# A change to a kernel

A Trainium2 kernel in Tile for eight cores. Each change is traced through the code before it is run; then its result is given, and at the end why.

## The inputs

From the reference program:

~~~python
kernel_name = 'mk_macaron_d1_jaxref_r4_a2a419'
~~~

The reference program's inputs, by name, type and shape, before any split over the cores:

~~~text
L0_attn_x: bfloat16 [4, 2048, 256]
L0_attn_Wq: bfloat16 [256, 256]
L0_attn_bq: bfloat16 [256]
L0_attn_Wk: bfloat16 [256, 256]
L0_attn_bk: bfloat16 [256]
L0_attn_Wv: bfloat16 [256, 256]
L0_attn_bv: bfloat16 [256]
L0_attn_Wo: bfloat16 [256, 256]
L0_attn_bo: bfloat16 [256]
L0_ffn_router_w: bfloat16 [256, 8]
L0_ffn_w1: bfloat16 [256, 1024]
L0_ffn_b1: bfloat16 [1024]
L0_ffn_w2: bfloat16 [1024, 256]
L0_ffn_b2: bfloat16 [256]
~~~

## The kernel

This version passes the check below. Lines that stand in the diff are not repeated here, as marked.

~~~python
import numpy as np
import ml_dtypes
import concourse.bass as bass
import concourse.tile as tile
from concourse import mybir
from concourse.libnrt import PhysicalAddress, logical_to_physical_core_id
from concourse.kernels.custom_comms.operand import get_peer_info
ACT = mybir.ActivationFunctionType
ALU = mybir.AluOpType
AX = mybir.AxisListType
F32 = mybir.dt.float32
BF = mybir.dt.bfloat16
ET = mybir.EngineType
P = 128
D = 256
NH = 16
NT = 8
CT = 4
CW = CT * P
NF = 8
SCALE = 0.25
EPS = 1e-5
GC0 = 0.7978845608028654
GC1 = 0.044715
def input_shard_spec():
    return {"L0_attn_x": (("core_a", "core_b"), "hbm", None)}
def _constants():
    half = 8
    inv = 1.0 / 10000.0 ** (np.arange(half, dtype=np.float32) / half)
    ang = np.outer(np.arange(2048, dtype=np.float32), inv)
    ang = np.concatenate([ang, ang], axis=-1)
    cs = np.concatenate([np.cos(ang), np.sin(ang)], axis=-1).astype(np.float32)
    table = np.zeros((8, 32, 1024), np.float32)
    for r in range(8):
        own = cs[(r % 2) * 1024 : (r % 2 + 1) * 1024]
        own = own.reshape(P, NT, 32).transpose(2, 1, 0).reshape(32, 1024)
        table[r] = own
    ident = np.eye(P, dtype=np.float32).astype(ml_dtypes.bfloat16)
# ... lines 39 to 45 stand in the diff
    for j in range(4):
        for d in range(16):
            sel[32 * j + d, 16 * j + d] = 1.0
        sel[32 * j + 16, 64 + j] = 1.0
    return table.reshape(256, 1024), ident, fold, sel
def _route(arm, dst_rank):
    rank = arm.logical % 8
    base = arm.logical - rank
    phys = logical_to_physical_core_id(base + dst_rank, arm.pa.node_id)
    info = get_peer_info(arm.pa, PhysicalAddress.from_phys(phys, node_id=arm.pa.node_id))
    return info.peer_pid, info.peer_routing_id, info.peer_dma_mask
def kernel(tc, ins, outs):
    nc = tc.nc
    table_np, ident_np, fold_np, sel_np = _constants()
    d_table = nc.inline_tensor(table_np, name="rope_table")
    d_ident = nc.inline_tensor(ident_np, name="ident_bf")
    d_fold = nc.inline_tensor(fold_np, name="fold_bf")
    d_sel = nc.inline_tensor(sel_np, name="sel_f32")
    pid = nc.sync.partition_id()
    x_in = ins["L0_attn_x"][0].rearrange("(p n) d -> p n d", n=NT)
    out_view = outs[0].rearrange("b (h p n) d -> (b h) p n d", h=2, n=NT)
    import contextlib
# ... lines 68 to 96 stand in the diff
        wraw = {}
        for k in ["Wk", "Wq", "Wv", "Wo"]:
# ... lines 99 to 209 stand in the diff
                for i in range(2):
                    for o in range(2):
                        nc.tensor.transpose(ps[:, i, o * P : (o + 1) * P], wraw[k][:, o, i * P : (i + 1) * P], ident[:])
# ... lines 213 to 257 stand in the diff
                    cc.remote_dma(kT[2 + c][:], kT[c][:], remote_sem=recv, pid=peer_pid, routing_id=rid, dma_engine_mask=mask)
# ... lines 259 to 339 stand in the diff
~~~

## The check

Each version is built for the chip and then run in the instruction-level simulator with its race detector on. The run must end, and the outputs must be finite and agree with the reference within bounds. A version can fail by a data race, a semaphore race, a deadlock, NaN or inf, wrong values, a read of memory that it has not written, or a refusal by the build. The simulator fills memory that was never written with NaN and refuses most reads of bytes that still belong to an earlier tile. Tile gives a tile its slot at its first write; tiles of one tag take their slots in the order in which the code first writes them, while other ready work may be reordered; a deadlock over slots is found when the kernel is built. The race detector takes semaphore waits and drains, with what follows from them, as order. Queue order serves between TensorE's matmuls and transposes, except in the row-tile case below; on another engine it does not order a compute instruction's write after an earlier compute instruction's read, whatever the distance. It also counts as data races, when nothing orders them, two engines on one PSUM bank and 32-partition quadrant, reads included; two matmuls from different row tiles of one tiling mode into one bank and quadrant; and two Pool instructions in which different Q7 cores both read or both write the same 16 partitions, the cores being counted from each operand's start partition. A wait on an engine's compute instruction covers its earlier compute instructions. Most reads of SBUF or PSUM bytes last written under another tensor's name are refused, padding included.

## Change 1, to the kernel above

~~~diff
--- before.py
+++ after.py
@@ -39,7 +39,7 @@
     fold = np.zeros((P, P), np.float32)
     for p in range(P):
         for m in range(P):
-            if p // 32 == m // 32 and m % 32 < 16 and (p % 32) % 16 == m % 32:
+            if p // 32 == m // 32 and p % 16 == m % 16:
                 fold[p, m] = 1.0
     fold = fold.astype(ml_dtypes.bfloat16)
     sel = np.zeros((P, 68), np.float32)
@@ -68,29 +68,36 @@
     with contextlib.ExitStack() as es:
         cp = es.enter_context(tc.sbuf_pool(name="const", bufs=1))
         wp = es.enter_context(tc.sbuf_pool(name="work", bufs=2))
-        ptp = es.enter_context(tc.sbuf_pool(name="pt", bufs=4))
-        ps_s = es.enter_context(tc.psum_pool(name="ps_s", bufs=2))
-        ps_a = es.enter_context(tc.psum_pool(name="ps_a", bufs=2))
-        ps_m = es.enter_context(tc.psum_pool(name="ps_m", bufs=2))
+        ptp = es.enter_context(tc.sbuf_pool(name="pt", bufs=6))
+        ps_s = es.enter_context(tc.psum_pool(name="ps_s", bufs=3))
+        ps_a = es.enter_context(tc.psum_pool(name="ps_a", bufs=1))
+        ps_m = es.enter_context(tc.psum_pool(name="ps_m", bufs=1))
         def ctile(shape, dt, name):
             return cp.tile(shape, dt, name=name, tag=name)
         def pmisc(shape, dt, name):
             return ps_m.tile(shape, dt, name=name, tag="misc")
-        xs = []
-        for c in range(2):
-            xt = ctile([P, CT, D], BF, f"x{c}")
-            nc.sync.dma_start(out=xt[:], in_=x_in[:, c * CT : (c + 1) * CT, :])
-            xs.append(xt)
+        def pbig(shape, dt, name):
+            return ps_s.tile(shape, dt, name=name, tag="s")
+        xp = [ctile([P, CT, D], BF, f"x{c}") for c in range(2)]
+        nc.sync.dma_start(out=xp[0][:], in_=x_in[:, 0:CT, :])
         ident = ctile([P, P], BF, "ident")
         nc.scalar.dma_start(out=ident[:], in_=d_ident[:, :])
         w1 = ctile([P, 2, 1024], BF, "w1")
         nc.scalar.dma_start(out=w1[:], in_=ins["L0_ffn_w1"].rearrange("(c p) f -> p c f", p=P))
-        w2 = ctile([P, NF, D], BF, "w2")
-        nc.scalar.dma_start(out=w2[:], in_=ins["L0_ffn_w2"].rearrange("(c p) f -> p c f", p=P))
         rw = ctile([P, 2, 8], BF, "rw")
         nc.sync.dma_start(out=rw[:], in_=ins["L0_ffn_router_w"].rearrange("(c p) f -> p c f", p=P))
         b1r = ctile([NF, P], BF, "b1r")
         nc.sync.dma_start(out=b1r[:], in_=ins["L0_ffn_b1"][:].rearrange("(t p) -> t p", p=P))
+        w2 = ctile([P, NF, D], BF, "w2")
+        nc.scalar.dma_start(out=w2[:], in_=ins["L0_ffn_w2"].rearrange("(c p) f -> p c f", p=P))
+        nc.sync.dma_start(out=xp[1][:], in_=x_in[:, CT:, :])
+        rope = ctile([P, 1024], F32, "rope")
+        for j in range(4):
+            nc.sync.dma_start(out=rope[32 * j : 32 * j + 32, :], in_=d_table[bass.ds(pid * 32, 32), :])
+        fold = ctile([P, P], BF, "fold")
+        nc.sync.dma_start(out=fold[:], in_=d_fold[:, :])
+        sel = ctile([P, 68], F32, "sel")
+        nc.sync.dma_start(out=sel[:], in_=d_sel[:, :])
         rows = ctile([1, 5, D], BF, "rows")
         for i, k in enumerate(["L0_ffn_b2", "L0_attn_bq", "L0_attn_bk", "L0_attn_bv", "L0_attn_bo"]):
             nc.gpsimd.dma_start(out=rows[0:1, i, :], in_=ins[k][:].unsqueeze(0))
@@ -99,111 +106,148 @@
             t = ctile([P, 2, D], BF, f"raw{k}")
             nc.gpsimd.dma_start(out=t[:], in_=ins[f"L0_attn_{k}"].rearrange("(c p) f -> p c f", p=P))
             wraw[k] = t
-        rope = ctile([P, 1024], F32, "rope")
-        for j in range(4):
-            nc.sync.dma_start(out=rope[32 * j : 32 * j + 32, :], in_=d_table[bass.ds(pid * 32, 32), :])
-        fold = ctile([P, P], BF, "fold")
-        nc.sync.dma_start(out=fold[:], in_=d_fold[:, :])
-        sel = ctile([P, 68], F32, "sel")
-        nc.sync.dma_start(out=sel[:], in_=d_sel[:, :])
         ones = ctile([1, CW], BF, "ones")
         nc.vector.memset(ones[:], 1.0)
         nhalf = ctile([P, CT], F32, "nhalf")
         nc.gpsimd.memset(nhalf[:], -0.5)
-        va = []
-        for c in range(4):
-            t = ctile([P, CT, NH, 32], BF, f"va{c}")
-            va.append(t)
+        warm = ctile([P, CW], BF, "warm")
+        nc.vector.memset(warm[:], 0.0)
+        va = [ctile([P, CT, NH, 32], BF, f"va{c}") for c in range(4)]
         for c in range(2):
             nc.gpsimd.memset(va[c][:, :, :, 16:32], 1.0)
         kT = [ctile([P, 4, CW], BF, f"kT{c}") for c in range(4)]
         qT = [ctile([P, 4, CW], BF, f"qT{c}") for c in range(2)]
-        b1ps = pmisc([P, NF], BF, "b1ps")
-        nc.tensor.transpose(b1ps[:], b1r[:], ident[:NF, :NF])
         b1 = ctile([P, NF], F32, "b1")
-        nc.vector.tensor_copy(b1[:], b1ps[:])
-        def layernorm(src, dst, tag):
+        wT = {}
+        bqk = {k: ctile([P, 4], F32, f"P{k}") for k in ("bq", "bk")}
+        bvb = ctile([P, D], F32, "bvb")
+        x1 = [ctile([P, CT, D], F32, f"x1_{c}") for c in range(2)]
+        x2 = ctile([P, NT, D], F32, "x2")
+        part = [ctile([P, CW], F32, f"part{g}") for g in range(4)]
+        recs = ctile([P, 4, NT, 4], F32, "recs")
+        def layernorm(src, dst, n, tag):
             st = wp.tile([P, CT, 6], F32, name=f"st{tag}", tag="st")
             mv = wp.tile([P, CT, 2], F32, name=f"mv{tag}", tag="mv")
             rs = wp.tile([P, CT], F32, name=f"rs{tag}", tag="rs")
-            for t in range(CT):
+            for t in range(n):
                 nc.vector.bn_stats(st[:, t, :], src[:, t, :])
                 nc.vector.bn_aggr(mv[:, t, :], st[:, t, :])
-            nc.gpsimd.tensor_scalar(rs[:], mv[:, :, 1], EPS, None, op0=ALU.add)
-            nc.gpsimd.tensor_tensor(rs[:], rs[:], nhalf[:], op=ALU.pow)
-            for t in range(CT):
+            nc.gpsimd.tensor_scalar(rs[:, :n], mv[:, :n, 1], EPS, None, op0=ALU.add)
+            nc.gpsimd.tensor_tensor(rs[:, :n], rs[:, :n], nhalf[:, :n], op=ALU.pow)
+            for t in range(n):
                 nc.vector.tensor_scalar(
                     dst[:, t, :], src[:, t, :], mv[:, t, 0:1], rs[:, t : t + 1],
                     op0=ALU.subtract, op1=ALU.mult,
                 )
-        def transposed(src, tag):
-            dst = wp.tile([P, 2, CW], BF, name=f"tT{tag}", tag="tT")
-            ps = pmisc([P, 2, CW], BF, f"tp{tag}")
+        def transposed(src, n, tag, split=False):
+            w = n * P
+            dst = wp.tile([P, 2, w], BF, name=f"tT{tag}", tag=f"tT{n}")
+            ps = pmisc([P, 2, w], BF, f"tp{tag}")
             for c in range(2):
-                for t in range(CT):
+                for t in range(n):
                     nc.tensor.transpose(ps[:, c, t * P : (t + 1) * P], src[:, t, c * P : (c + 1) * P], ident[:])
-            nc.vector.tensor_copy(dst[:], ps[:])
+                if split and c == 1:
+                    nc.scalar.copy(dst[:, c, :], ps[:, c, :])
+                elif split:
+                    nc.vector.tensor_copy(dst[:, c, :], ps[:, c, :])
+            if not split:
+                nc.vector.tensor_copy(dst[:], ps[:])
             return dst
-        def router(xnT, tag):
-            lp = pmisc([P, CT, 8], F32, f"lp{tag}")
-            for t in range(CT):
+        def router_mm(xnT, n, tag, lp):
+            for t in range(n):
                 for c in range(2):
                     nc.tensor.matmul(lp[:, t, :], lhsT=xnT[:, c, t * P : (t + 1) * P], rhs=rw[:, c, :],
                                      start=(c == 0), stop=(c == 1))
             m = wp.tile([P, CT, 1], F32, name=f"rm{tag}", tag="rm")
             l = wp.tile([P, CT, 8], F32, name=f"rl{tag}", tag="rl")
+            nc.vector.tensor_reduce(m[:, :n], lp[:, :n], axis=AX.X, op=ALU.max)
+            nc.vector.tensor_tensor(l[:, :n], lp[:, :n], m[:, :n].to_broadcast([P, n, 8]), op=ALU.subtract)
+            return l
+        def router_exp(l, n, tag):
             e = wp.tile([P, CT, 8], F32, name=f"re{tag}", tag="re")
+            nc.scalar.activation(e[:, :n], l[:, :n], ACT.Exp)
+            return e
+        def router_w(e, n, tag):
             z = wp.tile([P, CT, 1], F32, name=f"rz{tag}", tag="rz")
             top = wp.tile([P, CT, 8], F32, name=f"rt{tag}", tag="rt")
             w = wp.tile([P, CT, 1], F32, name=f"rw{tag}", tag="rwt", bufs=4)
-            nc.vector.tensor_reduce(m[:], lp[:], axis=AX.X, op=ALU.max)
-            nc.vector.tensor_tensor(l[:], lp[:], m[:].to_broadcast([P, CT, 8]), op=ALU.subtract)
-            nc.scalar.activation(e[:], l[:], ACT.Exp)
-            nc.vector.tensor_reduce(z[:], e[:], axis=AX.X, op=ALU.add)
-            nc.vector.reciprocal(z[:], z[:])
-            nc.vector.tensor_tensor(e[:], e[:], z[:].to_broadcast([P, CT, 8]), op=ALU.mult)
-            for t in range(CT):
+            nc.vector.tensor_reduce(z[:, :n], e[:, :n], axis=AX.X, op=ALU.add)
+            nc.vector.reciprocal(z[:, :n], z[:, :n])
+            nc.vector.tensor_tensor(e[:, :n], e[:, :n], z[:, :n].to_broadcast([P, n, 8]), op=ALU.mult)
+            for t in range(n):
                 nc.vector.max(top[:, t, :], e[:, t, :])
-            nc.vector.tensor_tensor(z[:], top[:, :, 0:1], top[:, :, 1:2], op=ALU.add)
-            nc.vector.reciprocal(z[:], z[:])
-            nc.vector.tensor_tensor(top[:, :, 0:2], top[:, :, 0:2], z[:].to_broadcast([P, CT, 2]), op=ALU.mult)
-            nc.vector.scalar_tensor_tensor(w[:], top[:, :, 0:1], 0.0, top[:, :, 1:2], op0=ALU.add, op1=ALU.add)
-            nc.vector.tensor_scalar(w[:], w[:], 0.5, None, op0=ALU.mult)
+            nc.vector.tensor_tensor(z[:, :n], top[:, :n, 0:1], top[:, :n, 1:2], op=ALU.add)
+            nc.vector.reciprocal(z[:, :n], z[:, :n])
+            nc.vector.tensor_tensor(top[:, :n, 0:2], top[:, :n, 0:2], z[:, :n].to_broadcast([P, n, 2]), op=ALU.mult)
+            nc.vector.scalar_tensor_tensor(w[:, :n], top[:, :n, 0:1], 0.0, top[:, :n, 1:2], op0=ALU.add, op1=ALU.add)
+            nc.vector.tensor_scalar(w[:, :n], w[:, :n], 0.5, None, op0=ALU.mult)
             return w
-        def ffn(src, dst, tag, direct):
-            xn = wp.tile([P, CT, D], BF, name=f"xn{tag}", tag="xn")
-            layernorm(src, xn, tag)
-            xnT = transposed(xn, tag)
-            hT = wp.tile([P, NF, CW], BF, name=f"hT{tag}", tag="hT")
+        def ffn2_mm(ps, hT, t):
             for f in range(NF):
-                ps = pmisc([P, CW], F32, f"hp{tag}{f}")
-                for c in range(2):
-                    nc.tensor.matmul(ps[:], lhsT=w1[:, c, f * P : (f + 1) * P], rhs=xnT[:, c, :],
-                                     start=(c == 0), stop=(c == 1))
-                if direct:
-                    nc.scalar.activation(hT[:, f, :], ps[:], ACT.Gelu_apprx_tanh, bias=b1[:, f : f + 1])
-                else:
-                    u = wp.tile([P, CW], BF, name=f"gu{tag}{f}", tag="gu")
-                    v = wp.tile([P, CW], BF, name=f"gv{tag}{f}", tag="gv")
-                    th = wp.tile([P, CW], BF, name=f"gt{tag}{f}", tag="gt")
-                    nc.vector.tensor_scalar(u[:], ps[:], b1[:, f : f + 1], None, op0=ALU.add)
-                    nc.vector.tensor_tensor(v[:], u[:], u[:], op=ALU.mult)
-                    nc.vector.tensor_scalar(v[:], v[:], GC1, 1.0, op0=ALU.mult, op1=ALU.add)
-                    nc.vector.tensor_tensor(v[:], v[:], u[:], op=ALU.mult)
-                    nc.scalar.activation(th[:], v[:], ACT.Tanh, scale=GC0)
-                    nc.vector.tensor_scalar(th[:], th[:], 1.0, 0.5, op0=ALU.add, op1=ALU.mult)
-                    nc.vector.tensor_tensor(hT[:, f, :], th[:], u[:], op=ALU.mult)
-            w = router(xnT, tag)
-            for t in range(CT):
-                ps = pmisc([P, D], F32, f"fp{tag}{t}")
-                for f in range(NF):
-                    nc.tensor.matmul(ps[:], lhsT=hT[:, f, t * P : (t + 1) * P], rhs=w2[:, f, :],
-                                     start=(f == 0), stop=False)
-                nc.tensor.matmul(ps[:], lhsT=ones[:, :P], rhs=rows[0:1, 0, :], start=False, stop=True)
-                nc.vector.scalar_tensor_tensor(dst[:, t, :], ps[:], w[:, t, :], src[:, t, :],
-                                               op0=ALU.mult, op1=ALU.add)
-        x1 = [ctile([P, CT, D], F32, f"x1_{c}") for c in range(2)]
-        wT = {}
+                nc.tensor.matmul(ps, lhsT=hT[:, f, t * P : (t + 1) * P], rhs=w2[:, f, :], start=(f == 0), stop=False)
+                if f % 2 == 1:
+                    yield 1
+            nc.tensor.matmul(ps, lhsT=ones[:, :P], rhs=rows[0:1, 0, :], start=False, stop=True)
+        def run(gen):
+            for _ in gen:
+                pass
+        def hidden_direct(xnT, n, tag):
+            w = n * P
+            hT = wp.tile([P, NF, w], BF, name=f"hT{tag}", tag=f"hT{n}", bufs=2 if n == 4 else 1)
+            k = 512 // w
+            for f0 in range(0, NF, 2 * k):
+                ps = pbig([P, 2, k, w], F32, f"hp{tag}{f0}")
+                for a in range(2):
+                    for b in range(k):
+                        f = f0 + a * k + b
+                        for c in range(2):
+                            nc.tensor.matmul(ps[:, a, b, :], lhsT=w1[:, c, f * P : (f + 1) * P], rhs=xnT[:, c, :],
+                                             start=(c == 0), stop=(c == 1))
+                for a in range(2):
+                    for b in range(k):
+                        f = f0 + a * k + b
+                        nc.scalar.activation(hT[:, f, :], ps[:, a, b, :], ACT.Gelu_apprx_tanh, bias=b1[:, f : f + 1])
+            return hT
+        def hidden_tanh(xnT, n, tag, out):
+            w = n * P
+            hT = wp.tile([P, NF, w], BF, name=f"hT{tag}", tag=f"hT{n}", bufs=2 if n == 4 else 1)
+            u = hT
+            k = 512 // w
+            s = 2 * k
+            th = {}
+            def tanh_part(f0):
+                v = wp.tile([P, s, w], BF, name=f"gv{tag}{f0}", tag="gv")
+                uu = u[:, f0 : f0 + s, :]
+                nc.vector.tensor_tensor(v[:], uu, uu, op=ALU.mult)
+                nc.vector.tensor_scalar(v[:], v[:], GC1, 1.0, op0=ALU.mult, op1=ALU.add)
+                nc.vector.tensor_tensor(v[:], v[:], uu, op=ALU.mult)
+                th[f0] = v
+            def finish_part(f0):
+                t = wp.tile([P, s, w], BF, name=f"gt{tag}{f0}", tag="gt")
+                nc.scalar.activation(t[:], th[f0][:], ACT.Tanh, scale=GC0)
+                nc.vector.tensor_scalar(t[:], t[:], 1.0, 0.5, op0=ALU.add, op1=ALU.mult)
+                nc.vector.tensor_tensor(hT[:, f0 : f0 + s, :], t[:], u[:, f0 : f0 + s, :], op=ALU.mult)
+            pend = None
+            for f0 in range(0, NF, k):
+                ps = pmisc([P, k, w], F32, f"hp{tag}{f0}")
+                for b in range(k):
+                    f = f0 + b
+                    for c in range(2):
+                        nc.tensor.matmul(ps[:, b, :], lhsT=w1[:, c, f * P : (f + 1) * P], rhs=xnT[:, c, :],
+                                         start=(c == 0), stop=(c == 1))
+                nc.vector.tensor_tensor(u[:, f0 : f0 + k, :], ps[:],
+                                        b1[:, f0 : f0 + k].unsqueeze(2).to_broadcast([P, k, w]), op=ALU.add)
+                if pend is not None and f0 % s == 0:
+                    finish_part(pend)
+                    pend = None
+                if f0 % s == s - k:
+                    pend = f0 + k - s
+                    tanh_part(pend)
+                yield 99
+            yield 99
+            finish_part(pend)
+            yield 99
+            out.append(hT)
         def prep_weights():
             for k in ["Wk", "Wq", "Wv", "Wo"]:
                 ps = pmisc([P, 2, D], BF, f"wps{k}")
@@ -213,45 +257,64 @@
                 if k in ("Wk", "Wq"):
                     t = ctile([P, 2, NH, 32], BF, f"T{k}")
                     v = ps[:].rearrange("p c (h d) -> p c h d", d=16)
-                    nc.vector.tensor_copy(t[:, :, :, 0:16], v)
-                    nc.vector.tensor_scalar(t[:, :, :, 16:24], v[:, :, :, 8:16], -1.0, None, op0=ALU.mult)
-                    nc.vector.tensor_copy(t[:, :, :, 24:32], v[:, :, :, 0:8])
+                    nc.scalar.copy(t[:, :, :, 0:16], v)
+                    nc.scalar.activation(t[:, :, :, 16:24], v[:, :, :, 8:16], ACT.Copy, scale=-1.0)
+                    nc.scalar.copy(t[:, :, :, 24:32], v[:, :, :, 0:8])
                 else:
                     t = ctile([P, 2, D], BF, f"T{k}")
-                    nc.vector.tensor_copy(t[:], ps[:])
+                    nc.scalar.copy(t[:], ps[:])
                 wT[k] = t
+        def prep_bias():
+            ps = pmisc([P, 8], F32, "bps")
             for i, k in ((1, "bq"), (2, "bk")):
                 t = ctile([1, NH, 32], BF, f"T{k}")
                 v = rows[0:1, i, :].rearrange("p (h d) -> p h d", d=16)
-                nc.vector.tensor_copy(t[:, :, 0:16], v)
-                nc.vector.tensor_scalar(t[:, :, 16:24], v[:, :, 8:16], -1.0, None, op0=ALU.mult)
-                nc.vector.tensor_copy(t[:, :, 24:32], v[:, :, 0:8])
-                wT[k] = t
-        def project(c):
-            xn = wp.tile([P, CT, D], BF, name=f"an{c}", tag="xn")
-            layernorm(x1[c], xn, f"a{c}")
-            xnT = transposed(xn, f"a{c}")
-            for dst, wk, bk in ((kT[c], "Wk", "bk"), (qT[c], "Wq", "bq")):
+                nc.gpsimd.tensor_copy(t[:, :, 0:16], v)
+                nc.gpsimd.tensor_scalar(t[:, :, 16:24], v[:, :, 8:16], -1.0, None, op0=ALU.mult)
+                nc.gpsimd.tensor_copy(t[:, :, 24:32], v[:, :, 0:8])
                 for g in range(4):
-                    ps = pmisc([P, CW], F32, f"pj{wk}{c}{g}")
+                    nc.tensor.matmul(ps[:, 4 * (i - 1) + g : 4 * (i - 1) + g + 1], lhsT=t[0:1, 4 * g : 4 * g + 4, :],
+                                     rhs=ones[0:1, 0:1], start=True, stop=True)
+            nc.scalar.copy(bqk["bq"][:], ps[:, 0:4])
+            nc.scalar.copy(bqk["bk"][:], ps[:, 4:8])
+            ps = pmisc([P, D], F32, "bvps")
+            nc.tensor.matmul(ps[:], lhsT=ones[0:1, :P], rhs=rows[0:1, 3, :], start=True, stop=True)
+            nc.scalar.copy(bvb[:], ps[:])
+        def k_group(c, g, xnT, pool):
+            ps = pool([P, CW], F32, f"pk{c}{g}")
+            for i in range(2):
+                nc.tensor.matmul(ps[:], lhsT=wT["Wk"][:, i, 4 * g : 4 * g + 4, :], rhs=xnT[:, i, :],
+                                 start=(i == 0), stop=(i == 1))
+            nc.vector.scalar_tensor_tensor(kT[c][:, g, :], ps[:], bqk["bk"][:, g : g + 1],
+                                           rope[:, c * CW : (c + 1) * CW], op0=ALU.add, op1=ALU.mult)
+            yield 2
+        def q_group(c, g, xnT, pool):
+            ps = pool([P, CW], F32, f"pq{c}{g}")
+            for i in range(2):
+                nc.tensor.matmul(ps[:], lhsT=wT["Wq"][:, i, 4 * g : 4 * g + 4, :], rhs=xnT[:, i, :],
+                                 start=(i == 0), stop=(i == 1))
+            r = wp.tile([P, CW], BF, name=f"rp{c}{g}", tag="rp")
+            nc.vector.scalar_tensor_tensor(r[:], ps[:], bqk["bq"][:, g : g + 1],
+                                           rope[:, c * CW : (c + 1) * CW], op0=ALU.add, op1=ALU.mult)
+            yield 99
+            ps = pool([P, CW], F32, f"pf{c}{g}")
+            nc.tensor.matmul(ps[:], lhsT=fold[:], rhs=r[:], start=True, stop=True)
+            nc.vector.tensor_copy(qT[c][:, g, :], ps[:])
+            yield 1
+        def v_proj(c, xnT, pool):
+            for t0 in range(0, CT, 2):
+                ps = pool([P, 2, D], F32, f"pv{c}{t0}")
+                for b in range(2):
+                    t = t0 + b
                     for i in range(2):
-                        nc.tensor.matmul(ps[:], lhsT=wT[wk][:, i, 4 * g : 4 * g + 4, :], rhs=xnT[:, i, :],
-                                         start=(i == 0), stop=False)
-                    nc.tensor.matmul(ps[:], lhsT=wT[bk][0:1, 4 * g : 4 * g + 4, :], rhs=ones[:], start=False, stop=True)
-                    r = wp.tile([P, CW], BF, name=f"rp{wk}{c}{g}", tag="rp")
-                    nc.vector.tensor_tensor(r[:], ps[:], rope[:, c * CW : (c + 1) * CW], op=ALU.mult)
-                    ps2 = pmisc([P, CW], F32, f"pf{wk}{c}{g}")
-                    nc.tensor.matmul(ps2[:], lhsT=fold[:], rhs=r[:], start=True, stop=True)
-                    nc.vector.tensor_copy(dst[:, g, :], ps2[:])
-            for t in range(CT):
-                ps = pmisc([P, D], F32, f"pv{c}{t}")
-                for i in range(2):
-                    nc.tensor.matmul(ps[:], lhsT=xnT[:, i, t * P : (t + 1) * P], rhs=wT["Wv"][:, i, :],
-                                     start=(i == 0), stop=False)
-                nc.tensor.matmul(ps[:], lhsT=ones[:, :P], rhs=rows[0:1, 3, :], start=False, stop=True)
-                nc.vector.tensor_copy(va[c][:, t, :, 0:16], ps[:].rearrange("p (h d) -> p h d", d=16))
+                        nc.tensor.matmul(ps[:, b, :], lhsT=xnT[:, i, t * P : (t + 1) * P], rhs=wT["Wv"][:, i, :],
+                                         start=(i == 0), stop=(i == 1))
+                    nc.vector.tensor_tensor(va[c][:, t, :, 0:16], ps[:, b, :].rearrange("p (h d) -> p h d", d=16),
+                                            bvb[:].rearrange("p (h d) -> p h d", d=16), op=ALU.add)
+                yield 2
         def exchange(c):
-            with tc.collective(replica_groups=[list(range(8))], shared_outs=[kT[2 + c][:], va[2 + c][:]], sems=1, alternate_barrier_sems=True) as cc:
+            with tc.collective(replica_groups=[list(range(8))], shared_outs=[kT[2 + c][:], va[2 + c][:]], sems=1,
+                               alternate_barrier_sems=True) as cc:
                 (recv,) = cc.sems
                 for arm in tc.SwitchCoreId([ET.Pool], n=128):
                     peer_pid, rid, mask = _route(arm, (arm.logical % 8) ^ 1)
@@ -259,81 +322,246 @@
                     cc.remote_dma(va[2 + c][:], va[c][:], remote_sem=recv, pid=peer_pid, routing_id=rid, dma_engine_mask=mask)
                     n = 2 * bin(mask).count("1")
                     cc.wait_inc(recv, n, acquire=[kT[2 + c][:], va[2 + c][:]])
-        def attend(qb, g, kts, acc, name):
-            for i, kt in enumerate(kts):
-                kc, kk = divmod(kt, CT)
-                for jp in range(2):
-                    s = ps_s.tile([P, 2, CW], F32, name=f"s{name}_{i}_{jp}", tag="s")
-                    for jj in range(2):
-                        j = 2 * jp + jj
-                        nc.tensor.matmul(s[:, jj, :], lhsT=kT[kc][32 * j : 32 * j + 32, g, kk * P : (kk + 1) * P],
-                                         rhs=qT[qb][32 * j : 32 * j + 32, g, :], start=True, stop=True,
-                                         tile_position=(32 * j, 0))
-                    pt = ptp.tile([P, 2, CW], BF, name=f"p{name}_{i}_{jp}", tag="pt")
-                    nc.scalar.activation(pt[:], s[:], ACT.Exp, scale=SCALE)
-                    for jj in range(2):
-                        j = 2 * jp + jj
-                        nc.tensor.matmul(acc[32 * j : 32 * j + 32, :], lhsT=va[kc][:, kk, 4 * g + j, :],
-                                         rhs=pt[:, jj, :], start=(i == 0), stop=(i == len(kts) - 1),
-                                         tile_position=(0, 32 * j))
-        def normalize(fin, ctx, g, name):
-            ps = pmisc([P, CT, 68], F32, f"nz{name}")
-            for t in range(CT):
-                nc.tensor.matmul(ps[:, t, :], lhsT=fin[:, t * P : (t + 1) * P], rhs=sel[:], start=True, stop=True)
-            rec = wp.tile([P, CT, 4, 1], F32, name=f"rec{name}", tag="rec")
-            nc.vector.reciprocal(rec[:], ps[:, :, 64:68].unsqueeze(3))
-            nc.vector.tensor_tensor(
-                ctx[:, :, g * 64 : (g + 1) * 64].rearrange("p t (j d) -> p t j d", d=16),
-                ps[:, :, 0:64].rearrange("p t (j d) -> p t j d", d=16),
-                rec[:].to_broadcast([P, CT, 4, 16]), op=ALU.mult)
-        x2 = [ctile([P, CT, D], F32, f"x2_{c}") for c in range(2)]
-        yb = [ctile([P, CT, D], BF, f"y_{c}") for c in range(2)]
-        rbuf = [ctile([P, 7, CT, D], BF, f"rbuf{c}") for c in range(2)]
-        def out_proj(c, ctx):
-            cT = transposed(ctx, f"c{c}")
-            for t in range(CT):
-                ps = pmisc([P, D], F32, f"po{c}{t}")
-                for i in range(2):
-                    nc.tensor.matmul(ps[:], lhsT=cT[:, i, t * P : (t + 1) * P], rhs=wT["Wo"][:, i, :],
-                                     start=(i == 0), stop=False)
-                nc.tensor.matmul(ps[:], lhsT=ones[:, :P], rhs=rows[0:1, 4, :], start=False, stop=True)
-                nc.vector.tensor_tensor(x2[c][:, t, :], ps[:], x1[c][:, t, :], op=ALU.add)
-        def gather(c):
-            with tc.collective(replica_groups=[list(range(8))], shared_outs=[rbuf[c][:]], sems=1, alternate_barrier_sems=True) as cc:
+        def gather(y, rbuf, t0, n):
+            with tc.collective(replica_groups=[list(range(8))], shared_outs=[rbuf[:]], sems=1,
+                               alternate_barrier_sems=True) as cc:
                 (recv,) = cc.sems
                 for arm in tc.SwitchCoreId([ET.Pool, ET.SP], n=128):
                     rank = arm.logical % 8
                     if rank == 0:
                         total = 0
-                        phys0 = logical_to_physical_core_id(arm.logical, arm.pa.node_id)
                         for r in range(1, 8):
                             src = PhysicalAddress.from_phys(
                                 logical_to_physical_core_id(arm.logical + r, arm.pa.node_id), node_id=arm.pa.node_id)
                             total += bin(get_peer_info(src, arm.pa).peer_dma_mask).count("1")
                         cc.wait_entry_barrier(synchronizes=[])
-                        cc.wait_inc(recv, total, acquire=[rbuf[c][:]])
-                        nc.sync.dma_start(out=out_view[0][:, c * CT : (c + 1) * CT, :], in_=yb[c][:])
+                        cc.wait_inc(recv, total, acquire=[rbuf[:]])
+                        nc.sync.dma_start(out=out_view[0][:, t0 : t0 + n, :], in_=y[:])
                         for r in range(1, 8):
-                            nc.sync.dma_start(out=out_view[r][:, c * CT : (c + 1) * CT, :], in_=rbuf[c][:, r - 1])
+                            nc.sync.dma_start(out=out_view[r][:, t0 : t0 + n, :], in_=rbuf[:, r - 1])
                     else:
                         peer_pid, rid, mask = _route(arm, 0)
-                        cc.remote_dma(rbuf[c][:, rank - 1], yb[c][:], remote_sem=recv, pid=peer_pid, routing_id=rid,
+                        cc.remote_dma(rbuf[:, rank - 1], y[:], remote_sem=recv, pid=peer_pid, routing_id=rid,
                                       dma_engine_mask=mask)
-        ffn(xs[0], x1[0], "f0", True)
-        prep_weights()
-        project(0)
-        exchange(0)
-        ffn(xs[1], x1[1], "f1", True)
-        project(1)
-        exchange(1)
-        for qb in range(2):
-            ctx = wp.tile([P, CT, D], BF, name=f"ctx{qb}", tag="ctx")
+        def mk_batches():
+            out = []
+            def seg(name, q0, n, kts, partial):
+                m = 512 // n
+                for g in range(4):
+                    for i in range(0, len(kts), m):
+                        out.append(dict(seg=name, q0=q0, n=n, g=g, kts=kts[i : i + m], first=i == 0,
+                                        last=i + m >= len(kts), partial=partial))
+            seg(0, 0, 512, list(range(0, 4)), 0)
+            seg(1, 0, 512, list(range(8, 12)), 1)
+            seg(2, 0, 512, list(range(4, 8)) + list(range(12, 16)), 2)
+            seg(3, 512, 256, list(range(16)), None)
+            seg(4, 768, 128, list(range(16)), None)
+            seg(5, 896, 128, list(range(16)), None)
+            for k, b in enumerate(out):
+                b["id"] = k
+            return out
+        batches = mk_batches()
+        acc_now = [None]
+        def emit_qk(b):
+            n, g = b["n"], b["g"]
+            tiles = [pbig([P, 2, CW], F32, f"s{b['id']}_{x}") for x in range(2)]
+            for m, kt in enumerate(b["kts"]):
+                kc, kk = divmod(kt, CT)
+                for j in range(4):
+                    nc.tensor.matmul(tiles[j // 2][:, j % 2, m * n : (m + 1) * n],
+                                     lhsT=kT[kc][32 * j : 32 * j + 32, g, kk * P : (kk + 1) * P],
+                                     rhs=qT[b["q0"] // CW][32 * j : 32 * j + 32, g, b["q0"] % CW : b["q0"] % CW + n],
+                                     start=True, stop=True, tile_position=(32 * j, 0))
+            b["s"] = tiles
+        def emit_exp(b):
+            b["p"] = []
+            for x in range(2):
+                pt = ptp.tile([P, 2, CW], BF, name=f"p{b['id']}_{x}", tag="pt")
+                nc.scalar.activation(pt[:], b["s"][x][:], ACT.Exp, scale=SCALE)
+                b["p"].append(pt)
+        def emit_pv(b):
+            n, g = b["n"], b["g"]
+            if b["first"]:
+                acc_now[0] = ps_a.tile([P, CW], F32, name=f"acc{b['id']}", tag="acc")
+            acc = acc_now[0]
+            for m, kt in enumerate(b["kts"]):
+                kc, kk = divmod(kt, CT)
+                for j in range(4):
+                    nc.tensor.matmul(acc[32 * j : 32 * j + 32, :n], lhsT=va[kc][:, kk, 4 * g + j, :],
+                                     rhs=b["p"][j // 2][:, j % 2, m * n : (m + 1) * n],
+                                     start=(b["first"] and m == 0), stop=(b["last"] and m == len(b["kts"]) - 1),
+                                     tile_position=(0, 32 * j))
+            if not b["last"]:
+                return None
+            with tc.high_priority():
+                if b["partial"] == 0:
+                    nc.vector.tensor_copy(part[g][:], acc[:])
+                    return None
+                if b["partial"] == 1:
+                    nc.vector.tensor_tensor(part[g][:], acc[:], part[g][:], op=ALU.add)
+                    return None
+                fin = wp.tile([P, CW], F32, name=f"fin{b['id']}", tag="fin", bufs=4)
+                if b["partial"] == 2:
+                    nc.vector.tensor_tensor(fin[:], acc[:], part[g][:], op=ALU.add)
+                else:
+                    nc.vector.tensor_copy(fin[:, :n], acc[:, :n])
+                return fin
+        ctx_of = {}
+        def norm_gen(fin, t0, n, g, name):
+            if g == 0:
+                ctx_of[t0] = wp.tile([P, n, D], BF, name=f"ctx{name}", tag=f"ctx{n}", bufs=1)
+            ctx = ctx_of[t0]
+            yield 99
+            ps = pmisc([P, n, 68], F32, f"nz{name}{g}")
+            for t in range(n):
+                nc.tensor.matmul(ps[:, t, :], lhsT=fin[:, t * P : (t + 1) * P], rhs=sel[:], start=True, stop=True)
+            rec = recs[:, g, t0 : t0 + n, :]
+            nc.vector.reciprocal(rec, ps[:, :, 64:68])
+            nc.vector.tensor_tensor(
+                ctx[:, :, g * 64 : (g + 1) * 64].rearrange("p t (j d) -> p t j d", d=16),
+                ps[:, :, 0:64].rearrange("p t (j d) -> p t j d", d=16),
+                rec.unsqueeze(3).to_broadcast([P, n, 4, 16]), op=ALU.mult)
+            yield 99
+        def finish_gen(t0, n, direct, rbuf):
+            tag = f"q{t0}"
+            ctx = ctx_of[t0]
+            cT = transposed(ctx, n, f"c{tag}")
+            yield 99
+            for a in range(0, n, 2):
+                k = min(2, n - a)
+                ps = pmisc([P, k, D], F32, f"po{tag}{a}")
+                for b in range(k):
+                    t = a + b
+                    for i in range(2):
+                        nc.tensor.matmul(ps[:, b, :], lhsT=cT[:, i, t * P : (t + 1) * P], rhs=wT["Wo"][:, i, :],
+                                         start=(i == 0), stop=False)
+                    nc.tensor.matmul(ps[:, b, :], lhsT=ones[:, :P], rhs=rows[0:1, 4, :], start=False, stop=True)
+                T = t0 + a
+                nc.vector.tensor_tensor(x2[:, T : T + k, :], ps[:], x1[T // CT][:, T % CT : T % CT + k, :], op=ALU.add)
+                yield 99
+            src = x2[:, t0 : t0 + n, :]
+            xn = wp.tile([P, n, D], BF, name=f"xn{tag}", tag=f"xn{n}", bufs=2 if n == 4 else 1)
+            layernorm(src, xn, n, tag)
+            yield 99
+            yield 99
+            if n > 2:
+                yield 99
+            xnT = transposed(xn, n, tag)
+            yield 99
+            lp = pmisc([P, CT, 8], F32, f"lp{tag}")
+            l = router_mm(xnT, n, tag, lp)
+            yield 99
+            e = router_exp(l, n, tag)
+            w = router_w(e, n, tag)
+            if direct:
+                hT = hidden_direct(xnT, n, tag)
+            else:
+                o = []
+                yield from hidden_tanh(xnT, n, tag, o)
+                hT = o[0]
+            y = wp.tile([P, n, D], BF, name=f"y{tag}", tag=f"y{tag}", bufs=1)
+            for t in range(n):
+                ps = pmisc([P, D], F32, f"fp{tag}{t}")
+                yield from ffn2_mm(ps[:], hT, t)
+                nc.vector.scalar_tensor_tensor(y[:, t, :], ps[:], w[:, t, :], x2[:, t0 + t, :],
+                                               op0=ALU.mult, op1=ALU.add)
+                yield 99
+            gather(y, rbuf, t0, n)
+        def start_gen(an):
+            for g in (1, 2, 3):
+                yield from k_group(0, g, an, pmisc)
+                if g == 1:
+                    yield from q_group(0, 1, an, pmisc)
+            exchange(0)
+            yield from q_group(0, 2, an, pmisc)
+            yield from q_group(0, 3, an, pmisc)
+        def chunk1_gen(hT, w):
+            for t0 in range(0, CT, 2):
+                ps = pmisc([P, 2, D], F32, f"fpB{t0}")
+                for b in range(2):
+                    yield from ffn2_mm(ps[:, b, :], hT, t0 + b)
+                for b in range(2):
+                    nc.vector.scalar_tensor_tensor(x1[1][:, t0 + b, :], ps[:, b, :], w[:, t0 + b, :], xp[1][:, t0 + b, :],
+                                                   op0=ALU.mult, op1=ALU.add)
+                yield 99
+            xn = wp.tile([P, CT, D], BF, name="anB", tag="xn4")
+            layernorm(x1[1], xn, CT, "aB")
+            yield 99
+            yield 99
+            yield 99
+            an = transposed(xn, CT, "aB")
+            yield 99
             for g in range(4):
-                acc = ps_a.tile([P, CW], F32, name=f"acc{qb}{g}", tag="acc")
-                attend(qb, g, list(range(16)), acc, f"{qb}{g}")
-                fin = wp.tile([P, CW], F32, name=f"fin{qb}{g}", tag="fin")
-                nc.vector.tensor_copy(fin[:], acc[:])
-                normalize(fin, ctx, g, f"{qb}{g}")
-            out_proj(qb, ctx)
-            ffn(x2[qb], yb[qb], f"g{qb}", qb == 1)
-            gather(qb)
+                yield from k_group(1, g, an, pmisc)
+            yield from v_proj(1, an, pmisc)
+            exchange(1)
+            for g in range(4):
+                yield from q_group(1, g, an, pmisc)
+        rbufs = {t0: ctile([P, 7, n, D], BF, f"rbuf{t0}") for t0, n in ((0, 4), (4, 2), (6, 1), (7, 1))}
+        with tc.manual_schedule(engines={ET.PE, ET.Activation}):
+            wps = pbig([P, 2, CW], F32, "warmps")
+            for i in range(8):
+                nc.tensor.matmul(wps[:, i % 2, :], lhsT=warm[:, :P], rhs=warm[:], start=True, stop=True)
+            b1ps = pmisc([P, NF], BF, "b1ps")
+            nc.tensor.transpose(b1ps[:], b1r[:], ident[:NF, :NF])
+            nc.vector.tensor_copy(b1[:], b1ps[:])
+            xn = wp.tile([P, CT, D], BF, name="xnA", tag="xn4")
+            layernorm(xp[0], xn, CT, "A")
+            xnT = transposed(xn, CT, "A", split=True)
+            lp = pmisc([P, CT, 8], F32, "lpA")
+            l = router_mm(xnT, CT, "A", lp)
+            hA = hidden_direct(xnT, CT, "A")
+            xnB = wp.tile([P, CT, D], BF, name="xnB", tag="xn4")
+            layernorm(xp[1], xnB, CT, "B")
+            e = router_exp(l, CT, "A")
+            w = router_w(e, CT, "A")
+            ps = pbig([P, CT, D], F32, "fpA")
+            for t in range(CT):
+                run(ffn2_mm(ps[:, t, :], hA, t))
+                nc.vector.scalar_tensor_tensor(x1[0][:, t, :], ps[:, t, :], w[:, t, :], xp[0][:, t, :],
+                                               op0=ALU.mult, op1=ALU.add)
+            xn = wp.tile([P, CT, D], BF, name="anA", tag="anA", bufs=1)
+            layernorm(x1[0], xn, CT, "aA")
+            xnTB = transposed(xnB, CT, "B")
+            lp = pmisc([P, CT, 8], F32, "lpB")
+            l = router_mm(xnTB, CT, "B", lp)
+            hB = hidden_direct(xnTB, CT, "B")
+            eB = router_exp(l, CT, "B")
+            prep_weights()
+            prep_bias()
+            an = transposed(xn, CT, "aA", split=True)
+            run(k_group(0, 0, an, pmisc))
+            run(q_group(0, 0, an, pmisc))
+            run(v_proj(0, an, pbig))
+            wB = router_w(eB, CT, "B")
+            queue = [start_gen(an), chunk1_gen(hB, wB)]
+            def pump(budget):
+                while queue and budget > 0:
+                    try:
+                        budget -= next(queue[0])
+                    except StopIteration:
+                        queue.pop(0)
+            seg_t = {2: (0, 4), 3: (4, 2), 4: (6, 1), 5: (7, 1)}
+            norms = []
+            emit_qk(batches[0])
+            for k, b in enumerate(batches):
+                emit_exp(b)
+                if k + 1 < len(batches):
+                    emit_qk(batches[k + 1])
+                fin = emit_pv(b)
+                if fin is not None:
+                    t0, n = seg_t[b["seg"]]
+                    norms.append(norm_gen(fin, t0, n, b["g"], f"n{t0}"))
+                    if b["g"] == 3:
+                        def late(t0=t0, n=n, direct=(t0 == 7)):
+                            for _ in range(3):
+                                yield 99
+                            yield from finish_gen(t0, n, direct, rbufs[t0])
+                        queue.append(late())
+                if norms and next(norms[0], None) is None:
+                    norms.pop(0)
+                pump(3 if k < 32 else 2)
+            for g in norms:
+                run(g)
+            while queue:
+                pump(1000)
~~~

### Trace

Step 1. Hunks in order.
- `fold`: columns 16..31 of each 32-group become copies of columns 0..15.
- Pools: `pt` 6 buffers, `ps_s` 3, `ps_a` 1, `ps_m` 1. `pbig` uses `ps_s` tag "s"; `pmisc` keeps tag "misc".
- Loads are reordered; `warm`, `bvb`, `bqk`, `part` and `recs` are new, and `x2` becomes one tile.
- `layernorm`, `transposed` and the router take `n`. Hidden layers are split into direct and tanh forms. `ffn2_mm` is a generator.
- Weight preparation moves to ScalarE; the bq and bk biases go through `bps`. K is no longer folded.
- Attention becomes 128 batches; `finish_gen`, `start_gen` and `chunk1_gen` are interleaved by `pump`, `norm_gen` by `next(norms[0], None)`.
- All runs under `manual_schedule(engines={ET.PE, ET.Activation})`. There are four gathers instead of two.

Step 2. PSUM size. The "s" tile `[P, 2, CW]` F32 is 4 KiB, 2 banks, times 3 = 6. `acc` is 1 bank. The largest misc tiles, `[P, 2, CW]` BF and `[P, 2, D]` F32, are 2 KiB, 1 bank. The total is 8 banks, exactly full. `fpA` `[P, 4, 256]` F32 is 4 KiB, and each matmul output stays in one bank.

Step 3. Is the unfolded K right? `kT` rows hold 16 cos products and 16 sin products; `qT` holds the rotated q twice. The dot product is q·(cos part) + q·(sin part), the rotated product. Bias columns: `4 * (i - 1) + g` gives bq 0..3 and bk 4..7, matching the two copies.

Step 4. Row tiles. In `emit_qk`, j = 0..3 write `tiles[j // 2][:, j % 2, ...]`, four different banks; for n = 256 the second `m` returns each row tile to its own bank. A reused slot is separated by its exp read. `emit_pv` uses column tiles on separate quadrants, and `start` is set once per quadrant, so no partial sum is cleared.

Step 5. Are the "s" slots enough? Batch k holds two tiles and `emit_qk(k+1)` needs two more from three slots. `emit_exp(b)` is traced before it, so the fourth tile waits on an exp already ahead in order. This closes.

Step 6. Are operands written before the batches read them? The pump budget is 3 for k < 32.
- k=0: k1 (2), q1 first half (99). k=1: q1 ends (1), k2 (2). k=2: k3 (2), `exchange(0)`, q2 half. k=3: q2 ends, q3 half. k=4: q3 ends, then chunk 1 starts.
- Batch 4 (g=1) is traced at k=3, after q1. Batch 16 reads `kT[2]`, traced at k=15, after the exchange at k=2.
- Chunk 1: `fpB0` closes at k=7 and `fpB2` at k=10; layernorm and its waits take k=11..13, the transpose k=14, K k=15 and 16, V k=17, `exchange(1)` k=18, and q ends at k=22. Batch 32 is traced at k=31. No read is early.

Step 7. The misc tag has one slot. Can one misc tile be open when another is first written? `ffn2_mm` has `if f % 2 == 1: yield 1`, so the pump can leave an accumulation half done. `next(norms[0], None)` runs before the pump in each iteration, and its second step first writes `nz`. In chunk 1, `fpB` is open across iterations, but no `fin` exists before k=39, so no norm is active. That part closes; the finish generators remain.

Step 8. Batch numbers: segment 0 is 0..15, segment 1 16..31, segment 2 32..63 (8 per g), segment 3 64..95 (8 per g: 64..71, 72..79, 80..87, 88..95). Segment 2's g=3 ends at k=63, which appends `late()` to an empty queue. The budget is now 2, so each yield of 99 takes one iteration.
- k=63, 64, 65: the three waits in `late`.
- k=66: transpose of ctx. k=67, 68: `po` for a=0 and 2.
- k=69: layernorm, yield; k=70: yield; k=71: yield for `n > 2`.
- k=72: transpose. k=73: router matmuls.
- k=74..81: `hidden_tanh`, k=1 for w=512, f0 = 0..7, one yield each.
- k=82: the yield after the loop. k=83: `finish_part(pend)`, yield.
- k=84: `fpq0` t=0 opens, yields after f=1 and f=3; the budget is spent. k=85: f=5, f=7. k=86: bias matmul, VectorE read, yield 99.
- k=87: t=1 opens and stops after f=3, with 4 of 8 weight matmuls traced.

Step 9. Norms nearby. Segment 3's g=2 ends at batch 87, so `fin` appears at k=87; the first `next` runs only to `yield 99`. At k=88 the second `next` executes `ps = pmisc([P, n, 68], ...)` and its matmuls, before `pump`. The t=1 tile still needs f=4..7, the bias matmul and `scalar_tensor_tensor`.

Step 10. Does anything release the slot? `ps_m` has `bufs=1`, and both tiles carry tag "misc". The `nz` matmul needs the slot of `fpq0` t=1. That slot is freed only after the VectorE read, which needs the remaining TensorE matmuls. Those are traced at k=88's and k=89's pumps, after `nz`. With PE named in `manual_schedule`, TensorE keeps the traced order, so `nz` waits on instructions behind it in its own stream. The cycle is nz matmul → release → stt → later PE matmul → nz matmul. Were PE free to reorder, the later matmuls could be moved ahead; the context's name and engine set point against that, though its definition is not printed.

Step 11. Other norms for comparison: nz at k=72 and k=80 meets only closed tiles; t=1 would close at k=89, t=2 at k=92, t=3 at k=95, and nz at k=96 comes after. The collision at k=88 is enough.

Step 12. Remaining places. GpSimd's compute touches only SBUF, `rows`, `rs` and bias tiles among it. `ACT.Copy` reads PSUM and writes SBUF, which is legal. `rbuf` tiles add 7·8·256·2 = 28,672 bytes per partition, the same as before. `warm` is written by a memset before use. `split` copies read a bank that TensorE still writes, but Tile orders same-bank pairs of two engines.

Step 13. Weighing: numerics, early reads and bank rules hold. The single misc slot is asked for by `nz` at k=88 while the half-accumulated `fpq0` t=1 holds it, and the TensorE order is fixed. The forecast is a deadlock over slots, found at build. The remaining doubt is whether the manual schedule is strict.

Verdict before the run: it deadlocks (chance of passing: 22 in 100).

### Result

The version deadlocked.

~~~text
concourse.bass_interp.DeadlockException: Deadlock detected!
Tile nzn42_3174 (needed by I-3175, InstMatmult from kernel.py::417) is waiting for a slot of tag 'misc' of pool 'ps_m' (bufs=1); all of that tag's slots are held by fpq01_3146.
If the tiles on a line above must be live at the same time, raise bufs= for their tag or give some of them another tag.
Core 0, ins I-3176, InstMatmult from kernel.py::417 deadlocked waiting for instruction I-3175, InstMatmult from kernel.py::417 to start in instruction I-3176
Core 0, ins I-3177, InstReciprocal from kernel.py::419 deadlocked waiting for instruction I-3175, InstMatmult from kernel.py::417 to complete in instruction I-3177
Core 0, ins I-3177, InstReciprocal from kernel.py::419 deadlocked waiting for instruction I-3176, InstMatmult from kernel.py::417 to complete in instruction I-3177
Core 0, ins I-3178, InstTensorTensor from kernel.py::420 deadlocked waiting for instruction I-3175, InstMatmult from kernel.py::417 to complete in instruction I-3178
Core 0, ins I-3178, InstTensorTensor from kernel.py::420 deadlocked waiting for instruction I-3177, InstReciprocal from kernel.py::419 to complete in instruction I-3178
Core 0, ins I-3178, InstTensorTensor from kernel.py::420 deadlocked waiting for instruction I-3176, InstMatmult from kernel.py::417 to complete in instruction I-3178
Core 0, ins I-3179, InstMatmult from kernel.py::187 deadlocked waiting for instruction I-3176, InstMatmult from kernel.py::417 to start in instruction I-3179
Core 0, ins I-3180, InstMatmult from kernel.py::187 deadlocked waiting for instruction I-3179, InstMatmult from kernel.py::187 to start in instruction I-3180
Core 0, ins I-3181, InstMatmult from kernel.py::187 deadlocked waiting for instruction I-3180, InstMatmult from kernel.py::187 to start in instruction I-3181
Core 0, ins I-3182, InstMatmult from kernel.py::187 deadlocked waiting for instruction I-
~~~

## Trying a fix

Steps 8 to 10 found it: `nzn42_3174` is that norm, `fpq01_3146` the half-traced holder of the one `misc` slot. A repair must close each `fp` tile before any norm. PSUM is full; postponing norms would leave `ctx1` released too late, after k=116.

~~~diff
--- before.py
+++ after.py
@@ -463,5 +463,5 @@
             for t in range(n):
                 ps = pmisc([P, D], F32, f"fp{tag}{t}")
-                yield from ffn2_mm(ps[:], hT, t)
+                run(ffn2_mm(ps[:], hT, t))
                 nc.vector.scalar_tensor_tensor(y[:, t, :], ps[:], w[:, t, :], x2[:, t0 + t, :],
                                                op0=ALU.mult, op1=ALU.add)
~~~

Each `fp` tile is now opened, accumulated and read before the pump returns, so every `nz` meets a closed tile, also in the norms drained after the loop. The tight place is `ctx1` with `bufs=1`: `finish_gen(6)` transposes its ctx at k=115, one iteration before the next `nz` at k=116 precedes a write to that slot. That order holds, but the margin is one iteration. Races that the deadlock hid remain the main risk. Chance of passing: 83 in 100.

The patched version passed the check.

The run confirms the diagnosis for the simulator; the patched version was not run on a chip. The patch cures the fault. It gives up the yields inside `finish_gen`'s accumulations, not the other interleaving. "postponing norms would leave `ctx1` released too late" goes too far: with the yields kept, the printed pump budgets put that release at k=120, so it does not hold for a norm held back beyond that. "A repair must close each `fp` tile before any norm" is too strict: the message also offers another tag, which was not tried. `chunk1_gen` still suspends with `fpB` open, safe while no norm is active; `ctx1` keeps one slot.

## Why change 1 failed

The pool line `ps_m` with `bufs=1` sets the rule: what frees a misc tile must not stand, in an engine's fixed order, behind the first write of another. TensorE keeps the emitted order under `manual_schedule`, so all matmuls of the first tile must be emitted before the other is first written. Before the change the pool had two slots, and straight-line code emitted each accumulation and its read together, with no suspension between them.

On a chip. The build stops while the instructions are being ordered, so no program exists and nothing reaches a chip.

The trace in hindsight. The forecast was right, and steps 8 to 10 decided it. Their recount of the iterations holds. Step 1's "All runs under `manual_schedule`" is too wide, since the input loads and the first memsets stand before that `with`. Step 10 rested on an unprinted definition of `manual_schedule`; the deadlock settles that doubt, since I-3179 was not moved ahead of I-3176. The patched version passed with that schedule and the single slot unchanged.

To carry over. When generators that share a tag are interleaved and an engine keeps the emitted order, list every yield at which open tiles can hold all of the tag's slots. Then check whether another generator can first write a tile of that tag on that engine before the work there that the release still needs is emitted.
